# A change to a kernel

A Trainium2 kernel in Tile for eight cores. Each change is traced through the code before it is run; then its result is given, and at the end why.

## The inputs

From the reference program:

~~~python
kernel_name = 'mk_seq_preln_d1_jaxref_r4_0d9228'
~~~

The reference program's inputs, by name, type and shape, before any split over the cores:

~~~text
L0_attn_x: bfloat16 [2, 2048, 256]
L0_attn_Wq: bfloat16 [256, 256]
L0_attn_bq: bfloat16 [256]
L0_attn_Wk: bfloat16 [256, 256]
L0_attn_bk: bfloat16 [256]
L0_attn_Wv: bfloat16 [256, 256]
L0_attn_bv: bfloat16 [256]
L0_attn_Wo: bfloat16 [256, 256]
L0_attn_bo: bfloat16 [256]
L0_attn_nrope_freq: bfloat16 [1]
L0_ffn_gate_w: bfloat16 [8, 256]
L0_ffn_w_up: bfloat16 [8, 768, 256]
L0_ffn_w_down: bfloat16 [8, 256, 384]
L0_ffn_sg_gate: bfloat16 [384, 256]
L0_ffn_sg_up: bfloat16 [384, 256]
L0_ffn_sg_down: bfloat16 [256, 384]
~~~

## The kernel

This version passes the check below.

~~~python
import math
import numpy as np
from concourse import mybir
from concourse.libnrt import (
    PhysicalAddress,
    get_dma_mask_from_physical,
    logical_to_physical_core_id,
)
import concourse.bass as bass
BF = mybir.dt.bfloat16
F32 = mybir.dt.float32
U32 = mybir.dt.uint32
AF = mybir.ActivationFunctionType
ALU = mybir.AluOpType
ET = mybir.EngineType
ALL8 = ("core_a", "core_b", "hbm")
GROUPS = [list(range(8))]
EPS = 1e-5
PI_LO = 3.1415925
def input_shard_spec():
    return {
        "L0_attn_x": ("core_a", ("core_b", "hbm"), None),
        "L0_ffn_w_up": (ALL8, None, None),
        "L0_ffn_w_down": (ALL8, None, None),
    }
def rank_address(arm, rank):
    logical = arm.logical - arm.logical % 8 + rank
    phys = logical_to_physical_core_id(logical, arm.node_id_4, trn_type="TRN2")
    return PhysicalAddress.from_phys(phys, node_id=arm.node_id_4)
def send_to(cc, arm, rank, out_ap, in_ap, sem):
    pa = rank_address(arm, rank)
    mask = get_dma_mask_from_physical(arm.pa.phys, pa.phys)
    cc.remote_dma(
        out_ap,
        in_ap,
        remote_sem=sem,
        pid=pa.pnc,
        routing_id=pa.rid,
        dma_engine_mask=mask,
    )
def arrivals_at(arm, rank, senders):
    me = rank_address(arm, rank)
    return sum(bin(get_dma_mask_from_physical(rank_address(arm, r).phys, me.phys)).count("1") for r in senders)
def kernel(tc, ins, outs):
    nc = tc.nc
    x_d = ins["L0_attn_x"]
    out = outs[0]
    part = np.arange(128)
    d = part % 64
    spatial = d >= 32
    j = (d - 32) % 16
    cols = np.zeros((128, 4), np.float32)
    cols[:, 0] = np.where(spatial, -j / 16.0, 0.0)
    cols[:, 1] = np.where(spatial, 2.0 * math.pi / 2047.0 * (1 - 3e-7), 0.0)
    cols[:, 2] = np.where(d < 48, 1.0, -1.0)
    cols[:, 3] = -math.pi / 2
    cols_d = nc.inline_tensor(cols, name="rope_cols")
    off_d = nc.inline_tensor(
        np.repeat(np.arange(4, dtype=np.float32)[:, None] * 512, 128, 1), name="rope_off")
    ident_d = nc.inline_tensor(np.eye(128).astype(mybir.dt.np(BF)), name="ident")
    with (
        tc.sbuf_pool(name="const", bufs=1) as cp,
        tc.sbuf_pool(name="work", bufs=1) as wp,
        tc.psum_pool(name="ps", bufs=1) as pp,
        tc.manual_schedule(engines={ET.PE, ET.Activation, ET.DVE}),
    ):
        def big(name, dt=F32):
            w = 512 if dt == F32 else 1024
            return pp.tile([128, 2, w], dt, name=name, tag="sc", bufs=3)
        def acc_tile(name, dt=F32):
            return pp.tile([128, 512 if dt == F32 else 1024], dt, name=name, tag="acc", bufs=2)
        x_sb = cp.tile([128, 4, 256], BF, name="x_sb")
        xr = x_d[0].rearrange("(a p) e -> p a e", p=128)
        freq = cp.tile([128, 1], BF, name="freq")
        rcol = cp.tile([128, 4], F32, name="rcol")
        ident = cp.tile([128, 128], BF, name="ident_b")
        wqk = cp.tile([128, 2, 2, 256], BF, name="wqk")
        wv = cp.tile([128, 2, 256], BF, name="wv")
        wo = cp.tile([128, 2, 256], BF, name="wo")
        brow = cp.tile([1, 2, 256], BF, name="brow")
        bvc = cp.tile([128, 2], BF, name="bvc")
        bob = cp.tile([128, 256], BF, name="bob")
        gate = cp.tile([8, 256], BF, name="gate")
        raw_up = cp.tile([128, 2, 6, 256], BF, name="raw_up")
        raw_dn = cp.tile([128, 2, 2, 384], BF, name="raw_dn")
        offc = cp.tile([128, 1], F32, name="offc")
        nc.sync.dma_start(out=x_sb[:, 0:2], in_=xr[:, 0:2])
        nc.scalar.dma_start(out=freq[:], in_=ins["L0_attn_nrope_freq"][None, :].to_broadcast([128, 1]))
        nc.sync.dma_start(out=x_sb[:, 2:4], in_=xr[:, 2:4])
        nc.scalar.dma_start(out=rcol[:], in_=cols_d[:, :])
        nc.scalar.dma_start(out=ident[:], in_=ident_d[:, :])
        def load_row(i, n):
            nc.sync.dma_start(out=brow[:, i], in_=ins[n][None, :])
        def load_kp(t, n):
            nc.sync.dma_start(out=t, in_=ins[n][:, :].rearrange("(k p) e -> p k e", p=128))
        load_kp(wqk[:, 0], "L0_attn_Wk")
        load_kp(wqk[:, 1], "L0_attn_Wq")
        load_row(0, "L0_attn_bk")
        load_row(1, "L0_attn_bq")
        load_kp(wv[:], "L0_attn_Wv")
        nc.sync.dma_start(out=raw_up[:, 0], in_=ins["L0_ffn_w_up"][0].rearrange("(f p) e -> p f e", p=128))
        nc.sync.dma_start(out=raw_dn[:, 0], in_=ins["L0_ffn_w_down"][0].rearrange("(k p) f -> p k f", p=128))
        nc.sync.dma_start(out=bvc[:], in_=ins["L0_attn_bv"][:].rearrange("(k p) -> p k", p=128))
        nc.sync.dma_start(out=raw_up[:, 1, 0:3], in_=ins["L0_ffn_sg_gate"][:, :].rearrange("(f p) e -> p f e", p=128))
        nc.sync.dma_start(out=raw_up[:, 1, 3:6], in_=ins["L0_ffn_sg_up"][:, :].rearrange("(f p) e -> p f e", p=128))
        nc.sync.dma_start(out=raw_dn[:, 1], in_=ins["L0_ffn_sg_down"][:, :].rearrange("(k p) f -> p k f", p=128))
        load_kp(wo[:], "L0_attn_Wo")
        nc.sync.dma_start(out=bob[:], in_=ins["L0_attn_bo"][None, :].to_broadcast([128, 256]))
        nc.sync.dma_start(out=gate[:], in_=ins["L0_ffn_gate_w"][:, :])
        ones = cp.tile([128, 512], BF, name="ones")
        nc.vector.memset(ones[:], 1.0)
        def warm(n):
            wt = acc_tile("warm")
            for _ in range(n):
                nc.tensor.matmul(wt[:], ones[:, 0:128], ones[:], start=True, stop=True)
        warm(11)
        nc.scalar.preload_act_table(AF.Silu)
        th = cp.tile([128, 1], F32, name="th")
        nc.scalar.activation(th[:], freq[:], AF.Tanh, scale=0.5)
        mhalf = cp.tile([128, 2], F32, name="mhalf")
        pos = cp.tile([128, 512], F32, name="pos")
        iota8 = cp.tile([128, 8], F32, name="iota8")
        def rstd_of(var_ap, n, name):
            ve = wp.tile([128, n], F32, name=name + "_ve", bufs=2)
            nc.vector.tensor_scalar(ve[:], var_ap, EPS, None, ALU.add)
            r = wp.tile([128, n], F32, name=name + "_r", bufs=2)
            nc.gpsimd.tensor_tensor(r[:], ve[:], mhalf[:, 0:n], ALU.pow)
            return r
        wsw = cp.tile([128, 2, 2, 256], BF, name="wsw")
        def swap_cols(src, dst, eng):
            s = src.rearrange("p (g t c) -> p g t c", t=2, c=16)
            t = dst.rearrange("p (g t c) -> p g t c", t=2, c=16)
            eng(t[:, :, 0], s[:, :, 1])
            eng(t[:, :, 1], s[:, :, 0])
        mv = cp.tile([128, 4, 2], F32, name="mv")
        xn = cp.tile([128, 4, 256], BF, name="xn")
        xnT = cp.tile([128, 2, 512], BF, name="xnT")
        u = cp.tile([128, 512], F32, name="u")
        ua = cp.tile([128, 512], F32, name="ua")
        sin_t = cp.tile([128, 512], BF, name="sin_t")
        cos_t = cp.tile([128, 512], BF, name="cos_t")
        swap_cols(wqk[:, 0].rearrange("p k e -> p (k e)"), wsw[:, 0].rearrange("p k e -> p (k e)"), nc.scalar.copy)
        rs = []
        bsw = cp.tile([1, 2, 256], BF, name="bsw")
        base = cp.tile([128, 1], F32, name="base")
        invf = cp.tile([128, 1], F32, name="invf")
        invs = cp.tile([128, 1], F32, name="invs")
        uoff = cp.tile([128, 1], F32, name="uoff")
        with tc.manual_schedule(engines={ET.Pool}):
            nc.gpsimd.memset(mhalf[:], -0.5)
            pid = nc.gpsimd.partition_id()
            nc.gpsimd.dma_start(out=offc[:], in_=off_d[bass.ds(pid % 4, 1), :].rearrange("a p -> p a"))
            nc.gpsimd.iota(pos[:], pattern=[[1, 512]], base=0, channel_multiplier=0, allow_small_or_imprecise_dtypes=True)
            for hh in range(2):
                sts = []
                for t in (hh * 2, hh * 2 + 1):
                    st = wp.tile([128, 6], F32, name="st", bufs=4)
                    nc.vector.bn_stats(st[:], x_sb[:, t])
                    sts.append(st)
                for t in (hh * 2, hh * 2 + 1):
                    nc.vector.bn_aggr(mv[:, t], sts[t % 2][:])
                rs.append(rstd_of(mv[:, hh * 2:hh * 2 + 2, 1], 2, "ln1"))
                if hh == 0:
                    nc.vector.tensor_scalar(base[:], th[:], 1700.0, 10000.0, ALU.mult, ALU.add)
                    nc.gpsimd.tensor_tensor(invf[:], base[:], rcol[:, 0:1], ALU.pow)
            nc.gpsimd.iota(iota8[:], pattern=[[1, 8]], base=0, channel_multiplier=0, allow_small_or_imprecise_dtypes=True)
            swap_cols(wqk[:, 1].rearrange("p k e -> p (k e)"), wsw[:, 1].rearrange("p k e -> p (k e)"), nc.gpsimd.tensor_copy)
            swap_cols(brow[:, 0:2].rearrange("p a e -> p (a e)"), bsw[:].rearrange("p a e -> p (a e)"), nc.gpsimd.tensor_copy)
        bcol = cp.tile([128, 8], F32, name="bcol")
        def bias_columns():
            bps = acc_tile("bps")
            for i in range(2):
                for m in range(2):
                    c = (i * 2 + m) * 2
                    nc.tensor.matmul(bps[:, c:c + 1], brow[:, i, m * 128:(m + 1) * 128], ones[0:1, 0:1], start=True, stop=True)
                    nc.tensor.matmul(bps[:, c + 1:c + 2], bsw[:, i, m * 128:(m + 1) * 128], ones[0:1, 0:1], start=True, stop=True)
            nc.vector.tensor_copy(bcol[:], bps[:, 0:8])
        def hs(hh):
            return slice(hh * 256, hh * 256 + 256)
        def transpose_half(hh):
            r1 = rs[hh]
            tp = acc_tile("tp", BF)
            for q in range(2):
                t = hh * 2 + q
                nc.vector.tensor_scalar(xn[:, t], x_sb[:, t], mv[:, t, 0:1], r1[:, q:q + 1], ALU.subtract, ALU.mult)
                for k in range(2):
                    nc.tensor.transpose(tp[:, k * 256 + q * 128:k * 256 + (q + 1) * 128], xn[:, t, k * 128:(k + 1) * 128], ident[:])
            return tp
        def evac_half(hh, tp):
            nc.scalar.copy(xnT[:, :, hs(hh)], tp[:, 0:512].rearrange("p (k q) -> p k q", k=2))
        def cos_half(hh):
            nc.scalar.activation(cos_t[:, hs(hh)], ua[:, hs(hh)], AF.Sin, bias=rcol[:, 3:4])
        def abs_half(hh):
            nc.vector.scalar_tensor_tensor(ua[:, hs(hh)], u[:, hs(hh)], -1.0, u[:, hs(hh)], ALU.mult, ALU.max)
        kT_t = [cp.tile([128, 1024], BF, name=f"kT{s}") for s in range(4)]
        vv_t = [cp.tile([128, 1040], BF, name=f"vv{s}") for s in range(4)]
        kT = [t[:].rearrange("p (m t) -> p m t", m=2) for t in kT_t]
        vv = [t[:].rearrange("p (c h e) -> p c h e", c=4, h=4) for t in vv_t]
        qT = cp.tile([128, 2, 512], BF, name="qT")
        nc.gpsimd.memset(vv[0][:, :, :, 64:65], 1.0)
        def project(i, m, hh, ps):
            for v, w in enumerate((wqk, wsw)):
                for k in range(2):
                    nc.tensor.matmul(ps[:, v * 256:(v + 1) * 256], w[:, i, k, m * 128:(m + 1) * 128], xnT[:, k, hs(hh)], start=(k == 0), stop=(k == 1))
            return ps
        def rope(ps, i, m, hh, dst, add=nc.vector):
            c = (i * 2 + m) * 2
            ta = wp.tile([128, 256], BF, name="ta", bufs=4)
            tb = wp.tile([128, 256], BF, name="tb", bufs=4)
            nc.vector.scalar_tensor_tensor(ta[:], ps[:, 0:256], bcol[:, c:c + 1], cos_t[:, hs(hh)], ALU.add, ALU.mult)
            nc.vector.scalar_tensor_tensor(tb[:], ps[:, 256:512], bcol[:, c + 1:c + 2], sin_t[:, hs(hh)], ALU.add, ALU.mult)
            add.tensor_tensor(dst[:, hs(hh)], ta[:], tb[:], ALU.add)
        def bank(name):
            return big(name)[:, 0]
        tp0 = transpose_half(0)
        nc.vector.tensor_tensor(invs[:], invf[:], rcol[:, 1:2], ALU.mult)
        nc.vector.tensor_scalar(uoff[:], offc[:], invs[:], -PI_LO, ALU.mult, ALU.add)
        nc.vector.tensor_scalar(u[:], pos[:], invs[:], uoff[:], ALU.mult, ALU.add)
        evac_half(0, tp0)
        nc.scalar.activation(sin_t[:], u[:], AF.Sin, scale=rcol[:, 2:3])
        abs_half(0)
        cos_half(0)
        tp1 = transpose_half(1)
        bias_columns()
        abs_half(1)
        pk00 = project(0, 0, 0, bank("pk00"))
        pq00 = project(1, 0, 0, bank("pq00"))
        evac_half(1, tp1)
        cos_half(1)
        nc.scalar.preload_act_table(AF.Exp)
        rope(pk00, 0, 0, 0, kT[0][:, 0])
        rope(pq00, 1, 0, 0, qT[:, 0])
        pk01 = project(0, 0, 1, bank("pk01"))
        rope(pk01, 0, 0, 1, kT[0][:, 0])
        pq01 = project(1, 0, 1, acc_tile("pq01"))
        rope(pq01, 1, 0, 1, qT[:, 0])
        pk1 = [project(0, 1, hh, acc_tile(f"pk1{hh}")) for hh in range(2)]
        for hh in range(2):
            rope(pk1[hh], 0, 1, hh, kT[0][:, 1], nc.gpsimd)
        def own_q1():
            pq1 = [project(1, 1, hh, acc_tile(f"pq1{hh}")) for hh in range(2)]
            for hh in range(2):
                rope(pq1[hh], 1, 1, hh, qT[:, 1])
        def own_v():
            for a in range(2):
                vps = acc_tile(f"vps{a}")
                for t in (a * 2, a * 2 + 1):
                    for k in range(2):
                        nc.tensor.matmul(vps[:, (t % 2) * 256:(t % 2 + 1) * 256], xnT[:, k, t * 128:(t + 1) * 128], wv[:, k], start=(k == 0), stop=(k == 1))
                nc.vector.tensor_copy(vv[0][:, a * 2:a * 2 + 2, :, 0:64], vps[:].rearrange("p (b h e) -> p b h e", b=2, h=4))
        def exchange(bufs, stream):
            with tc.collective(replica_groups=GROUPS, shared_outs=[bufs[s][:] for s in (1, 2, 3)], sems=3, stream=stream) as cc:
                for arm in tc.SwitchCoreId([ET.Pool], n=256):
                    r = arm.logical % 8
                    for s in (1, 2, 3):
                        send_to(cc, arm, r // 4 * 4 + (r - s) % 4, bufs[s][:], bufs[0][:], cc.sems[s - 1])
                for s in (1, 2, 3):
                    cc.wait_inc(cc.sems[s - 1], 16, acquire=[bufs[s][:]])
        wt_own = cp.tile([128, 2304], BF, name="wt_own")
        wt_sh = cp.tile([128, 2304], BF, name="wt_sh")
        wt_all = cp.tile([128, 8, 2304], BF, name="wt_all")
        def tr_up(which, dst, k):
            tp = acc_tile("tw", BF) if which == 0 else big("tw", BF)[:, 0]
            for f in range(6):
                nc.tensor.transpose(tp[:, f * 128:(f + 1) * 128], raw_up[:, which, f, k * 128:(k + 1) * 128], ident[:])
            nc.vector.tensor_copy(dst[:, k * 768:(k + 1) * 768], tp[:, 0:768])
        def tr_down(which, dst):
            tp = acc_tile("tw2", BF) if which == 0 else big("tw2", BF)[:, 0]
            for f in range(3):
                for k in range(2):
                    c = (f * 2 + k) * 128
                    nc.tensor.transpose(tp[:, c:c + 128], raw_dn[:, which, k, f * 128:(f + 1) * 128], ident[:])
            nc.vector.tensor_copy(dst[:, 1536:2304], tp[:, 0:768])
        def gather_weights():
            with tc.collective(replica_groups=GROUPS, shared_outs=[wt_all[:]], sems=1, stream="w") as cc:
                inc = cc.remote_dma_broadcast_einops(wt_all[:], wt_own[:], remote_sem=cc.sems[0], repeat="R p f -> S p R f")
                cc.wait_inc(cc.sems[0], inc, acquire=[wt_all[:]])
        gateT = cp.tile([128, 2, 8], BF, name="gateT")
        def tr_gate():
            gps = big("gps", BF)[:, 0]
            for k in range(2):
                nc.tensor.transpose(gps[:, k * 8:(k + 1) * 8], gate[:, k * 128:(k + 1) * 128], ident[0:8, 0:8])
            nc.vector.tensor_copy(gateT[:].rearrange("p k e -> p (k e)"), gps[:, 0:16])
        def scores(half, m, s, c2):
            sc = big("sc")
            for kc in range(2):
                for jj in range(2):
                    nc.tensor.matmul(
                        sc[:, jj, kc * 256:(kc + 1) * 256],
                        kT[s][jj * 64:(jj + 1) * 64, m, (c2 * 2 + kc) * 128:(c2 * 2 + kc + 1) * 128],
                        qT[jj * 64:(jj + 1) * 64, m, half * 256:(half + 1) * 256],
                        start=True, stop=True)
            return sc
        def exps(sc, s):
            if s == 0:
                p = wp.tile([128, 2, 512], BF, name="p0", bufs=8)
            else:
                p = wp.tile([128, 2, 512], BF, name="p", bufs=6)
            nc.scalar.activation(p[:], sc[:], AF.Exp, scale=0.125)
            return p
        def attn_av(acc, p, m, s, c2, first, last):
            for kc in range(2):
                for jj in range(2):
                    for qt in range(2):
                        f = first and kc == 0 and jj == 0 and qt == 0
                        nc.tensor.matmul(
                            acc[:, qt, jj],
                            p[:, jj, kc * 256 + qt * 128:kc * 256 + (qt + 1) * 128],
                            vv[s][:, c2 * 2 + kc, m * 2 + jj],
                            start=f, stop=(last and kc == 1), skip_group_check=True)
        ao = [cp.tile([128, 2, 4, 64], BF, name=f"ao{h}") for h in range(2)]
        lsum = [cp.tile([128, 2, 2, 2], F32, name=f"lsum{h}") for h in range(2)]
        xb = cp.tile([128, 4, 256], F32, name="xb")
        def residual():
            bw = big("bw")[:, 0]
            for k in range(2):
                nc.tensor.matmul(bw[:, 0:256], bvc[:, k:k + 1].to_broadcast([128, 128]), wo[:, k], start=(k == 0), stop=(k == 1))
            bsum = cp.tile([128, 256], F32, name="bsum")
            nc.vector.tensor_tensor(bsum[:], bw[:, 0:256], bob[:], ALU.add)
            for t in range(4):
                nc.gpsimd.tensor_tensor(xb[:, t], x_sb[:, t], bsum[:], ALU.add)
        def normalise(half, m, acc):
            nc.vector.tensor_copy(lsum[half][:, :, m], acc[:, :, :, 64])
            rl = wp.tile([128, 2, 2, 1], F32, name="rl", bufs=2)
            nc.vector.reciprocal(rl[:, :, :, 0], lsum[half][:, :, m])
            nc.vector.tensor_tensor(ao[half][:, :, m * 2:m * 2 + 2], acc[:, :, :, 0:64], rl[:].to_broadcast([128, 2, 2, 64]), ALU.mult)
        fins = {key: cp.tile([128, 8, w], BF, name=f"fin{key[0]}{key[1]}") for key, w in (((0, 0), 512), ((1, 0), 256), ((1, 1), 256))}
        def clear_fins():
            for f in fins.values():
                nc.gpsimd.memset(f[:, 1:8], 0.0)
        class Half:
            pass
        def chain(half):
            h = Half()
            def misc(name, dt=F32):
                if half == 0:
                    return big(name, dt)[:, 0]
                return acc_tile(name, dt)
            def stage_wo_t():
                tp = misc("tp2", BF)
                for k in range(2):
                    for qt in range(2):
                        nc.tensor.transpose(tp[:, k * 256 + qt * 128:k * 256 + (qt + 1) * 128], ao[half][:, qt, k * 2:k * 2 + 2].rearrange("p h e -> p (h e)"), ident[:])
                h.aoT = wp.tile([128, 2, 256], BF, name="aoT", bufs=2)
                nc.vector.tensor_copy(h.aoT[:].rearrange("p k q -> p (k q)"), tp[:, 0:512])
            def stage_wo():
                ps = misc("ops")
                for qt in range(2):
                    o = ps[:, qt * 256:(qt + 1) * 256]
                    for k in range(2):
                        nc.tensor.matmul(o, h.aoT[:, k, qt * 128:(qt + 1) * 128], wo[:, k], start=(k == 0), stop=(k == 1))
                h.x2 = wp.tile([128, 2, 256], F32, name="x2", bufs=2)
                mv2 = wp.tile([128, 2, 2], F32, name="mv2", bufs=2)
                nc.vector.tensor_tensor(h.x2[:].rearrange("p a b -> p (a b)"), ps[:], xb[:, half * 2:half * 2 + 2].rearrange("p a b -> p (a b)"), ALU.add)
                for qt in range(2):
                    st = wp.tile([128, 6], F32, name="st", bufs=4)
                    nc.vector.bn_stats(st[:], h.x2[:, qt])
                    nc.vector.bn_aggr(mv2[:, qt], st[:])
                h.mv2, h.r2 = mv2, rstd_of(mv2[:, :, 1], 2, "ln2")
            def stage_xn():
                mv2, r2 = h.mv2, h.r2
                h.xn2 = wp.tile([128, 2, 256], BF, name="xn2", bufs=2)
                for qt in range(2):
                    nc.vector.tensor_scalar(h.xn2[:, qt], h.x2[:, qt], mv2[:, qt, 0:1], r2[:, qt:qt + 1], ALU.subtract, ALU.mult)
            def stage_xt():
                h.xT = wp.tile([128, 2, 256], BF, name="xT", bufs=2)
                tp = misc("tp3", BF)
                for k in range(2):
                    for qt in range(2):
                        nc.tensor.transpose(tp[:, k * 256 + qt * 128:k * 256 + (qt + 1) * 128], h.xn2[:, qt, k * 128:(k + 1) * 128], ident[:])
                nc.vector.tensor_copy(h.xT[:].rearrange("p k q -> p (k q)"), tp[:, 0:512])
            def stage_gate():
                lg = misc("lg")
                for qt in range(2):
                    for k in range(2):
                        nc.tensor.matmul(lg[:, qt * 8:(qt + 1) * 8], h.xT[:, k, qt * 128:(qt + 1) * 128], gateT[:, k], start=(k == 0), stop=(k == 1))
                lgs = wp.tile([128, 2, 8], F32, name="lgs", bufs=2)
                nc.vector.tensor_copy(lgs[:].rearrange("p a b -> p (a b)"), lg[:, 0:16])
                mx = wp.tile([128, 2, 8], F32, name="mx", bufs=2)
                mi = wp.tile([128, 2, 8], U32, name="mi", bufs=2)
                for qt in range(2):
                    nc.vector.max(mx[:, qt], lgs[:, qt])
                dl = wp.tile([128, 2], F32, name="dl", bufs=2)
                nc.vector.tensor_tensor(dl[:], mx[:, :, 0], mx[:, :, 1], ALU.subtract)
                h.tw = wp.tile([128, 2], F32, name="tw", bufs=2)
                h.dl = dl
                for qt in range(2):
                    nc.vector.max_index(mi[:, qt], mx[:, qt], lgs[:, qt])
                mf = wp.tile([128, 2, 2, 1], F32, name="mf", bufs=2)
                nc.vector.tensor_copy(mf[:, :, :, 0], mi[:, :, 0:2])
                oh = wp.tile([128, 2, 2, 8], F32, name="oh", bufs=2)
                nc.vector.tensor_tensor(oh[:], iota8[:, None, None, :].to_broadcast([128, 2, 2, 8]), mf[:].to_broadcast([128, 2, 2, 8]), ALU.is_equal)
                h.oh = oh
            def stage_comb():
                oh = h.oh
                nc.scalar.activation(h.tw[:], h.dl[:], AF.Tanh, scale=0.5)
                w12 = wp.tile([128, 2, 2, 1], F32, name="w12", bufs=2)
                nc.vector.tensor_scalar(w12[:, :, 0, 0], h.tw[:], 0.5, 0.5, ALU.mult, ALU.add)
                nc.vector.tensor_scalar(w12[:, :, 1, 0], h.tw[:], -0.5, 0.5, ALU.mult, ALU.add)
                nc.vector.tensor_tensor(oh[:], oh[:], w12[:].to_broadcast([128, 2, 2, 8]), ALU.mult)
                h.comb = wp.tile([128, 2, 8], BF, name="comb", bufs=2)
                nc.vector.tensor_tensor(h.comb[:], oh[:, :, 0], oh[:, :, 1], ALU.add)
                h.cbs = wp.tile([128, 8, 256], BF, name="cbs", bufs=2)
                h.xs = wp.tile([128, 8, 2, 256], BF, name="xs", bufs=2)
            def stage_cb(g):
                cb = misc("cb")
                for e in range(2):
                    for qt in range(2):
                        c = e * 256 + qt * 128
                        nc.tensor.matmul(cb[:, c:c + 128], h.comb[:, qt, g * 2 + e:g * 2 + e + 1].to_broadcast([128, 128]), ident[:], start=True, stop=True)
                nc.scalar.copy(h.cbs[:, g * 2:g * 2 + 2].rearrange("p e q -> p (e q)"), cb[:])
            def stage_xs(e):
                nc.vector.tensor_tensor(h.xs[:, e], h.xT[:], h.cbs[:, None, e].to_broadcast([128, 2, 256]), ALU.mult)
            h.wo_t, h.wo, h.xn, h.xt, h.gate, h.comb_, h.cb, h.xs_ = stage_wo_t, stage_wo, stage_xn, stage_xt, stage_gate, stage_comb, stage_cb, stage_xs
            return h
        halves = [chain(h) for h in range(2)]
        order = [(h, m, 0, c) for m in range(2) for h in range(2) for c in range(2)]
        order += [(h, m, s, c) for h in range(2) for s in (1, 2, 3) for m in range(2) for c in range(2)]
        fillers = {
            0: [own_q1],
            1: [own_v, lambda: exchange(vv_t, "v")],
            4: [lambda: tr_up(0, wt_own, 0)],
            5: [lambda: tr_up(0, wt_own, 1)],
            6: [lambda: tr_down(0, wt_own), gather_weights],
            11: [lambda: tr_up(1, wt_sh, 0)],
            13: [lambda: tr_up(1, wt_sh, 1)],
            15: [lambda: tr_down(1, wt_sh)],
            16: [tr_gate, clear_fins],
            17: [residual],
        }
        hA, hB = halves
        for k, st in ((21, hA.wo_t), (22, hA.wo), (24, hA.xn), (26, hA.xt), (27, hA.gate), (29, hA.comb_)):
            fillers.setdefault(k, []).append(st)
        LOOK = 2
        n = len(order)
        sc_q, p_q, accs = {}, {}, {}
        def emit_scores(i):
            sc_q[i] = scores(*order[i])
        own_at = {8: (0, 0, 0), 9: (0, 0, 1), 10: (0, 1, 0), 11: (0, 1, 1), 22: (1, 0, 0), 24: (1, 0, 1), 26: (1, 1, 0), 28: (1, 1, 1)}
        def emit_av(i):
            h, m, s, c = order[i]
            first = (h, m) not in accs
            if first:
                accs[(h, m)] = acc_tile("acc")[:, 0:260].rearrange("p (a b e) -> p a b e", a=2, b=2)
            last = s == 3 and c == 1
            attn_av(accs[(h, m)], p_q[i], m, s, c, first, last)
            if last:
                normalise(h, m, accs[(h, m)])
        for i in range(LOOK):
            emit_scores(i)
        exchange(kT_t, "k")
        for i in range(n):
            p_q[i] = exps(sc_q[i], order[i][2])
            if i + LOOK < n:
                emit_scores(i + LOOK)
            if i >= 1 and order[i - 1][2]:
                emit_av(i - 1)
            if i in own_at:
                h_, m_, c_ = own_at[i]
                emit_av(order.index((h_, m_, 0, c_)))
            for f in fillers.get(i, []):
                f()
        nc.scalar.preload_act_table(AF.Silu)
        dst_all = out[:, :, :].flatten_outer_dims().rearrange("(r h t p) e -> h p r t e", r=8, h=2, t=2, p=128)
        def finish(half, qts, yp):
            c0, c1 = qts[0] * 256, (qts[-1] + 1) * 256
            fin = fins[(half, qts[0])]
            nc.vector.tensor_tensor(fin[:, 0], yp[:, c0:c1], halves[half].x2[:].rearrange("p a b -> p (a b)")[:, c0:c1], ALU.add)
            with tc.collective(replica_groups=GROUPS, shared_outs=[fin[:, 1:8]], sems=1, stream=f"fin{half}{qts[0]}") as cc:
                for arm in tc.SwitchCoreId([ET.Pool], n=256):
                    r = arm.logical % 8
                    if r == 0:
                        cc.wait_entry_barrier(synchronizes=[])
                        cc.wait_inc(cc.sems[0], arrivals_at(arm, 0, range(1, 8)), acquire=[fin[:, 1:8]])
                    else:
                        send_to(cc, arm, 0, fin[:, r], fin[:, 0], cc.sems[0])
            for i, t in enumerate(qts):
                nc.sync.dma_start(out=dst_all[half][:, :, t], in_=fin[:, :, i * 256:(i + 1) * 256])
        def weights(e):
            return wt_sh[:] if e == 0 else wt_all[:, e - 1]
        def plain(h, es):
            us = [(h, e, f, 0, 256) for e in es for f in range(3)]
            return [us[i:i + 2] for i in range(0, len(us), 2)]
        groups = plain(0, [0]) + plain(0, range(1, 9)) + plain(1, range(5))
        for q in range(2):
            for e in range(5, 9):
                groups.append([(1, e, f, q * 128, 128) for f in range(3)])
        yps = {}
        def up(group):
            gu = big("gu")
            guf = gu[:].rearrange("p a b -> p (a b)")
            wd = group[0][4]
            ng = len(group)
            for b, (h, e, f, q0, _) in enumerate(group):
                w = weights(e)
                hf = halves[h]
                for part_ in range(2):
                    for k in range(2):
                        c0 = k * 768 + part_ * 384 + f * 128
                        o0 = b * 2 * wd + part_ * wd
                        xin = hf.xT[:, k, q0:q0 + wd] if part_ == 0 or e == 0 else hf.xs[:, e - 1, k, q0:q0 + wd]
                        nc.tensor.matmul(guf[:, o0:o0 + wd], w[:, c0:c0 + 128], xin, start=(k == 0), stop=(k == 1))
            v = guf[:, 0:ng * 2 * wd].rearrange("p (b g q) -> p b g q", b=ng, g=2)
            s = wp.tile([128, 512], BF, name="s", bufs=4)
            hh = wp.tile([128, 512], BF, name="h", bufs=4)
            sv = s[:, 0:ng * wd].rearrange("p (b q) -> p b q", b=ng)
            hv = hh[:, 0:ng * wd].rearrange("p (b q) -> p b q", b=ng)
            nc.scalar.activation(sv, v[:, :, 0], AF.Silu)
            nc.vector.tensor_tensor(hv, sv, v[:, :, 1], ALU.mult)
            return hv
        def down(group, hv):
            for b, (h, e, f, q0, wd) in enumerate(group):
                if h not in yps:
                    yps[h] = acc_tile("yp")
                w = weights(e)
                for qt in range(q0 // 128, (q0 + wd) // 128):
                    c0 = qt * 128 - q0
                    nc.tensor.matmul(yps[h][:, qt * 256:(qt + 1) * 256], hv[:, b, c0:c0 + 128], w[:, 1536 + f * 256:1536 + (f + 1) * 256],
                                     start=(e == 0 and f == 0 and qt == 0), stop=(e == 8 and f == 2), skip_group_check=True)
            h, e, f, q0, wd = group[-1]
            if (e, f) == (8, 2):
                finish(h, list(range(q0 // 128, (q0 + wd) // 128)), yps[h])
        steps = {
            0: [lambda: hA.xs_(1)],
            1: [lambda: hA.xs_(2), lambda: hA.cb(2), hB.wo_t],
            2: [lambda: hA.xs_(3), hB.wo],
            3: [lambda: hA.xs_(4), lambda: hA.cb(3)],
            4: [lambda: hA.xs_(5), hB.xn],
            5: [lambda: hA.xs_(6), hB.xt],
            6: [lambda: hA.xs_(7), hB.gate],
            7: [hB.comb_],
            8: [lambda: hB.cb(0)],
            9: [lambda: hB.cb(1), lambda: hB.xs_(0), lambda: hB.xs_(1)],
            10: [lambda: hB.cb(2), lambda: hB.xs_(2), lambda: hB.xs_(3)],
            11: [lambda: hB.cb(3), lambda: hB.xs_(4), lambda: hB.xs_(5)],
            12: [lambda: hB.xs_(6), lambda: hB.xs_(7)],
        }
        hv = {}
        hv[0] = up(groups[0])
        emit_av(n - 1)
        hA.cb(0)
        hv[1] = up(groups[1])
        hA.xs_(0)
        hA.cb(1)
        for i, g in enumerate(groups):
            if i + 2 < len(groups):
                hv[i + 2] = up(groups[i + 2])
            for st in steps.get(i, []):
                st()
            down(g, hv[i])
~~~

## The check

Each version is built for the chip and then run in the instruction-level simulator with its race detector on. The run must end, and the outputs must be finite and agree with the reference within bounds. A version can fail by a data race, a semaphore race, a deadlock, NaN or inf, wrong values, a read of memory that it has not written, or a refusal by the build. The simulator fills memory that was never written with NaN and refuses most reads of bytes that still belong to an earlier tile. Tile gives a tile its slot at its first write; tiles of one tag take their slots in the order in which the code first writes them, while other ready work may be reordered; a deadlock over slots is found when the kernel is built. The race detector takes semaphore waits and drains, with what follows from them, as order. Queue order serves between TensorE's matmuls and transposes, except in the row-tile case below; on another engine it does not order a compute instruction's write after an earlier compute instruction's read, whatever the distance. It also counts as data races, when nothing orders them, two engines on one PSUM bank and 32-partition quadrant, reads included; two matmuls from different row tiles of one tiling mode into one bank and quadrant; and two Pool instructions in which different Q7 cores both read or both write the same 16 partitions, the cores being counted from each operand's start partition. A wait on an engine's compute instruction covers its earlier compute instructions. Most reads of SBUF or PSUM bytes last written under another tensor's name are refused, padding included.

## Change 1, to the kernel above

~~~diff
--- before.py
+++ after.py
@@ -164,8 +164,8 @@
                     nc.vector.tensor_scalar(base[:], th[:], 1700.0, 10000.0, ALU.mult, ALU.add)
                     nc.gpsimd.tensor_tensor(invf[:], base[:], rcol[:, 0:1], ALU.pow)
             nc.gpsimd.iota(iota8[:], pattern=[[1, 8]], base=0, channel_multiplier=0, allow_small_or_imprecise_dtypes=True)
+            swap_cols(brow[:, 0:2].rearrange("p a e -> p (a e)"), bsw[:].rearrange("p a e -> p (a e)"), nc.gpsimd.tensor_copy)
             swap_cols(wqk[:, 1].rearrange("p k e -> p (k e)"), wsw[:, 1].rearrange("p k e -> p (k e)"), nc.gpsimd.tensor_copy)
-            swap_cols(brow[:, 0:2].rearrange("p a e -> p (a e)"), bsw[:].rearrange("p a e -> p (a e)"), nc.gpsimd.tensor_copy)
         bcol = cp.tile([128, 8], F32, name="bcol")
         def bias_columns():
             bps = acc_tile("bps")
@@ -188,10 +188,6 @@
             return tp
         def evac_half(hh, tp):
             nc.scalar.copy(xnT[:, :, hs(hh)], tp[:, 0:512].rearrange("p (k q) -> p k q", k=2))
-        def cos_half(hh):
-            nc.scalar.activation(cos_t[:, hs(hh)], ua[:, hs(hh)], AF.Sin, bias=rcol[:, 3:4])
-        def abs_half(hh):
-            nc.vector.scalar_tensor_tensor(ua[:, hs(hh)], u[:, hs(hh)], -1.0, u[:, hs(hh)], ALU.mult, ALU.max)
         kT_t = [cp.tile([128, 1024], BF, name=f"kT{s}") for s in range(4)]
         vv_t = [cp.tile([128, 1040], BF, name=f"vv{s}") for s in range(4)]
         kT = [t[:].rearrange("p (m t) -> p m t", m=2) for t in kT_t]
@@ -201,46 +197,60 @@
         def project(i, m, hh, ps):
             for v, w in enumerate((wqk, wsw)):
                 for k in range(2):
-                    nc.tensor.matmul(ps[:, v * 256:(v + 1) * 256], w[:, i, k, m * 128:(m + 1) * 128], xnT[:, k, hs(hh)], start=(k == 0), stop=(k == 1))
+                    nc.tensor.matmul(ps[v], w[:, i, k, m * 128:(m + 1) * 128], xnT[:, k, hs(hh)], start=(k == 0), stop=(k == 1))
             return ps
-        def rope(ps, i, m, hh, dst, add=nc.vector):
+        def rope(ps, i, m, cs, dst, add=None, act=False):
             c = (i * 2 + m) * 2
-            ta = wp.tile([128, 256], BF, name="ta", bufs=4)
-            tb = wp.tile([128, 256], BF, name="tb", bufs=4)
-            nc.vector.scalar_tensor_tensor(ta[:], ps[:, 0:256], bcol[:, c:c + 1], cos_t[:, hs(hh)], ALU.add, ALU.mult)
-            nc.vector.scalar_tensor_tensor(tb[:], ps[:, 256:512], bcol[:, c + 1:c + 2], sin_t[:, hs(hh)], ALU.add, ALU.mult)
-            add.tensor_tensor(dst[:, hs(hh)], ta[:], tb[:], ALU.add)
+            n = cs.stop - cs.start
+            ta = wp.tile([128, 512], BF, name="ta", bufs=4)
+            tb = wp.tile([128, 512], BF, name="tb", bufs=4)
+            for v, (t, tab) in enumerate(((ta, cos_t), (tb, sin_t))):
+                if act:
+                    pa = wp.tile([128, 512], BF, name="pa", bufs=4)
+                    nc.scalar.activation(pa[:, 0:n], ps[v], AF.Identity, bias=bcol[:, c + v:c + v + 1])
+                    nc.vector.tensor_tensor(t[:, 0:n], pa[:, 0:n], tab[:, cs], ALU.mult)
+                else:
+                    nc.vector.scalar_tensor_tensor(t[:, 0:n], ps[v], bcol[:, c + v:c + v + 1], tab[:, cs], ALU.add, ALU.mult)
+            def final():
+                (add or nc.vector).tensor_tensor(dst[:, cs], ta[:, 0:n], tb[:, 0:n], ALU.add)
+            return final
+        def two(ps):
+            return ps[:, 0:256], ps[:, 256:512]
         def bank(name):
             return big(name)[:, 0]
         tp0 = transpose_half(0)
         nc.vector.tensor_tensor(invs[:], invf[:], rcol[:, 1:2], ALU.mult)
         nc.vector.tensor_scalar(uoff[:], offc[:], invs[:], -PI_LO, ALU.mult, ALU.add)
         nc.vector.tensor_scalar(u[:], pos[:], invs[:], uoff[:], ALU.mult, ALU.add)
+        nc.vector.scalar_tensor_tensor(ua[:], u[:], -1.0, u[:], ALU.mult, ALU.max)
         evac_half(0, tp0)
         nc.scalar.activation(sin_t[:], u[:], AF.Sin, scale=rcol[:, 2:3])
-        abs_half(0)
-        cos_half(0)
+        nc.scalar.activation(cos_t[:], ua[:], AF.Sin, bias=rcol[:, 3:4])
         tp1 = transpose_half(1)
+        warm(2)
+        pk00 = project(0, 0, 0, two(bank("pk00")))
         bias_columns()
-        abs_half(1)
-        pk00 = project(0, 0, 0, bank("pk00"))
-        pq00 = project(1, 0, 0, bank("pq00"))
+        pq00 = project(1, 0, 0, two(bank("pq00")))
         evac_half(1, tp1)
-        cos_half(1)
         nc.scalar.preload_act_table(AF.Exp)
-        rope(pk00, 0, 0, 0, kT[0][:, 0])
-        rope(pq00, 1, 0, 0, qT[:, 0])
-        pk01 = project(0, 0, 1, bank("pk01"))
-        rope(pk01, 0, 0, 1, kT[0][:, 0])
-        pq01 = project(1, 0, 1, acc_tile("pq01"))
-        rope(pq01, 1, 0, 1, qT[:, 0])
-        pk1 = [project(0, 1, hh, acc_tile(f"pk1{hh}")) for hh in range(2)]
-        for hh in range(2):
-            rope(pk1[hh], 0, 1, hh, kT[0][:, 1], nc.gpsimd)
+        f0 = rope(pk00, 0, 0, hs(0), kT[0][:, 0])
+        f1 = rope(pq00, 1, 0, hs(0), qT[:, 0])
+        f0()
+        f1()
+        pk01 = project(0, 0, 1, two(bank("pk01")))
+        pq01 = project(1, 0, 1, two(acc_tile("pq01")))
+        f0 = rope(pk01, 0, 0, hs(1), kT[0][:, 0], act=True)
+        f0()
+        f1 = rope(pq01, 1, 0, hs(1), qT[:, 0])
+        f1()
+        def own_k1():
+            for hh in range(2):
+                rope(project(0, 1, hh, two(acc_tile(f"pk1{hh}"))), 0, 1, hs(hh), kT[0][:, 1], nc.gpsimd)()
         def own_q1():
-            pq1 = [project(1, 1, hh, acc_tile(f"pq1{hh}")) for hh in range(2)]
+            pq1 = big("pq1")
             for hh in range(2):
-                rope(pq1[hh], 1, 1, hh, qT[:, 1])
+                project(1, 1, hh, (pq1[:, 0, hs(hh)], pq1[:, 1, hs(hh)]))
+            rope((pq1[:, 0], pq1[:, 1]), 1, 1, slice(0, 512), qT[:, 1], act=True)()
         def own_v():
             for a in range(2):
                 vps = acc_tile(f"vps{a}")
@@ -325,9 +335,6 @@
             nc.vector.reciprocal(rl[:, :, :, 0], lsum[half][:, :, m])
             nc.vector.tensor_tensor(ao[half][:, :, m * 2:m * 2 + 2], acc[:, :, :, 0:64], rl[:].to_broadcast([128, 2, 2, 64]), ALU.mult)
         fins = {key: cp.tile([128, 8, w], BF, name=f"fin{key[0]}{key[1]}") for key, w in (((0, 0), 512), ((1, 0), 256), ((1, 1), 256))}
-        def clear_fins():
-            for f in fins.values():
-                nc.gpsimd.memset(f[:, 1:8], 0.0)
         class Half:
             pass
         def chain(half):
@@ -417,15 +424,16 @@
         order = [(h, m, 0, c) for m in range(2) for h in range(2) for c in range(2)]
         order += [(h, m, s, c) for h in range(2) for s in (1, 2, 3) for m in range(2) for c in range(2)]
         fillers = {
-            0: [own_q1],
-            1: [own_v, lambda: exchange(vv_t, "v")],
+            0: [own_k1, lambda: exchange(kT_t, "k")],
+            1: [own_q1],
+            2: [own_v, lambda: exchange(vv_t, "v")],
             4: [lambda: tr_up(0, wt_own, 0)],
             5: [lambda: tr_up(0, wt_own, 1)],
             6: [lambda: tr_down(0, wt_own), gather_weights],
             11: [lambda: tr_up(1, wt_sh, 0)],
             13: [lambda: tr_up(1, wt_sh, 1)],
             15: [lambda: tr_down(1, wt_sh)],
-            16: [tr_gate, clear_fins],
+            16: [tr_gate],
             17: [residual],
         }
         hA, hB = halves
@@ -448,7 +456,6 @@
                 normalise(h, m, accs[(h, m)])
         for i in range(LOOK):
             emit_scores(i)
-        exchange(kT_t, "k")
         for i in range(n):
             p_q[i] = exps(sc_q[i], order[i][2])
             if i + LOOK < n:
~~~

### Trace

1. The diff, hunk by hunk.
   - Pool: the `bsw` swap now precedes the `wsw[:, 1]` swap.
   - `cos_half` and `abs_half` go. `ua` and `cos_t` are made at 512 columns.
   - `project` writes `ps[v]`. `rope` takes a column slice, widens `ta`/`tb` to 512, adds tag `pa` (bufs 4, ScalarE `Identity`) and returns `final`.
   - Prologue: `warm(2)` takes a tile of tag "acc". `bias_columns` moves behind `pk00`.
   - `own_k1` becomes filler 0, with `exchange(kT_t, "k")` after it. `own_q1` moves to 1 on one "sc" tile of two banks, and `own_v` with its exchange to 2.
   - `clear_fins` is deleted, definition and call. It touched `fins[...][:, 1:8]`.

2. Pool swaps. One reads `brow` and writes `bsw`; the other reads `wqk[:, 1]` and writes `wsw[:, 1]`. The tensors are disjoint and every operand starts at partition 0, so each Q7 core stays on its own partitions. Both are written before `bias_columns` and `pq00`, their first readers.

3. Is `ua` complete before `cos_t` reads it? `nc.vector.scalar_tensor_tensor(ua[:], u[:], -1.0, u[:], ...)` stands after the write of all 512 columns of `u`, and the `Sin` over `ua[:]` follows it. Values equal those of the two halves.

4. Tag "acc", two slots: warm, tp0, tp1, warm2, bps, pq01. Can PE block for ever?
   - warm2 needs one of the earlier slots. In strict rotation that is tp0's, freed by `evac_half(0, tp0)`, already issued.
   - bps would, in strict rotation, need tp1's slot, whose reader `evac_half(1, tp1)` is written later, on ScalarE. That evacuation waits for the tp1 transposes, which precede bps on PE, and for `sin_t` and `cos_t`, which need `u` and `ua`, ahead of tp1's work on VectorE. Nothing there waits on bps, so no cycle forms. If warm2's slot is taken instead, its accesses are earlier PE work.
   - pq01 needs the evacuated tp1 or the copied bps; both readers are already issued.

5. Tag "sc", three slots: pk00, pq00, pk01, then sc0, sc1, sc2, sc3, pq1, sc4. At i=0 sc2 takes pk01's slot after its two `Identity` reads. At i=1 `exps` of sc1 is issued, sc3 takes sc0's slot, and pq1 takes sc1's. At i=2 `exps` of sc2 is issued and sc4 takes its slot. ScalarE order is exps(1), the two `pa` reads of pq1, exps(2); PE reaches pq1 needing only exps(1). No cycle here either.

6. Is `own_q1` sound in PSUM? For hh=0 and 1, `project` writes 256 columns of bank v with `start=(k == 0)`. The second half's start clears the bank's bits, not its data, as the Trainium skill's PSUM page states; the first half's group is complete by then. The read `rope((pq1[:, 0], pq1[:, 1]), ...)` comes after both, on ScalarE only. All matmuls use 128 rows, so no row tiles mix.

7. Readers of the moved tensors. `scores` first uses m=1 at order index 4, emitted at i=2. `own_k1` ran at i=0 and `own_q1` at i=1, so `kT[0][:, 1]` and `qT[:, 1]` are written. Index 2 (half 1, m=0), emitted at i=0, has `pq01` behind it. The first AV over `vv[0]` is at i=8; `own_v` is at 2. The k exchange is emitted after both halves of `own_k1`, so its source `kT[0]` is complete.

8. `pa`: four tiles in all (pk01 two, pq1 two), bufs 4. `Identity` takes a [128, 1] fp32 bias from `bcol`, PSUM in, bf16 SBUF out, which is legal. The multiply has two SBUF inputs at partition 0. The activation page names identity among the cheap functions of every set, so the preloaded Exp set serves.

9. SBUF bytes per partition, small tiles padded to 32.
   - Const: through `brow`, `bob` and `gate` 8192; `raw_up`+`raw_dn` 9216; `ones` 1024; `pos` 2048; `wsw` 2048; `xn`+`xnT` 4096; `u`+`ua` 4096; sin+cos 2048; `bsw` 1024; kT 8192; vv 8320; `qT` 2048; weight tiles 46080; `ao` 2048; `xb` 4096; `bsum` 1024; `fins` 16384; `ident` 256; small 512. Sum 122752.
   - Work: p0 16384, p 12288, ta+tb 8192, pa 4096, s+h 8192, aoT 2048, x2 4096, xn2 2048, xT 2048, cbs 8192, xs 16384, small 1472. Sum 85440.

10. `clear_fins`. Which lines write `fin[:, 1:8]` now? `finish` writes `fin[:, 0]` locally. Rank r≠0 executes `send_to(cc, arm, 0, fin[:, r], fin[:, 0], cc.sems[0])`, whose destination lies on rank 0. Thus rank 0 gets slots 1 to 7 remotely, seven senders, and waits for them.
    - On rank 3, say, nothing arrives: no arm sends to rank 3, and its arm has no `wait_inc`. Its seven slots have no writer.
    - Yet `nc.sync.dma_start(out=dst_all[half][:, :, t], in_=fin[:, :, i * 256:(i + 1) * 256])` is outside the `SwitchCoreId` arms and runs on every core over all eight slots.
    - For half 0 (w=512, qts 0 and 1) it is met at the first `finish`, twice; later for keys (1, 0) and (1, 1).

11. Does anything else close this? `shared_outs=[fin[:, 1:8]]` declares the region but moves no bytes on ranks 1 to 7. The const pool has one buffer per name and no other tile covers those bytes. Before, `nc.gpsimd.memset(f[:, 1:8], 0.0)` filled them with zeros; that was the only local writer. The Trainium skill does not say that a DMA source may be unwritten, and the memory holds the NaN fill. The NaN also goes into the output of ranks 1 to 7.

12. Ranking. The slots, banks, space and order of steps 2 to 9 close. The certain fault is step 10: on seven of eight cores the output DMA reads seven eighths of `fin` that no instruction wrote. It is met as a read of never-written memory, with NaN in those cores' outputs as its second face. The remaining doubt is whether ranks other than 0 are inspected, and under which of the two names it is reported. The forecast is a failure by reading unwritten memory.

Verdict before the run: it reads memory that it has not written, or goes out of bounds (chance of passing: 14 in 100).

### Result

The version read memory that it had not written, or went out of bounds.

~~~text
concourse.bass_interp.WorkerFailure: Worker process crashed during simulation: 2 (exit code 1), 3 (exit code 1), 4 (exit code 1), 5 (exit code 1), 6 (exit code 1), 7 (exit code 1), 8 (exit code 1)
Worker 2 raised RuntimeError: Attempt to read data for sbuf tensor fin00_308 (id: 75) accessed memory that's partially uninitialized
(The other workers' errors are in this exception's `raised`, and on stderr.)
~~~

## Trying a fix

Step 10 found this fault: `fin00_308` is the tile of `fins[(0, 0)]`, and workers 2 to 8 are likely ranks 1 to 7, whose `fin[:, 1:8]` has no writer. Restoring `clear_fins` supplies one before the unchanged output DMA, for all three tiles.

~~~diff
--- before.py
+++ after.py
@@ -336,4 +336,7 @@
             nc.vector.tensor_tensor(ao[half][:, :, m * 2:m * 2 + 2], acc[:, :, :, 0:64], rl[:].to_broadcast([128, 2, 2, 64]), ALU.mult)
         fins = {key: cp.tile([128, 8, w], BF, name=f"fin{key[0]}{key[1]}") for key, w in (((0, 0), 512), ((1, 0), 256), ((1, 1), 256))}
+        def clear_fins():
+            for f in fins.values():
+                nc.gpsimd.memset(f[:, 1:8], 0.0)
         class Half:
             pass
@@ -434,5 +437,5 @@
             13: [lambda: tr_up(1, wt_sh, 1)],
             15: [lambda: tr_down(1, wt_sh)],
-            16: [tr_gate],
+            16: [tr_gate, clear_fins],
             17: [residual],
         }
~~~

The three memsets write slots 1 to 7 of every `fins` tile on every core, so both output DMAs of the first `finish` and those of the later two read written bytes. On rank 0 the sends still land after the collective's entry barrier, as in the passing kernel. No space is added. The remaining risk is a race or wrong value in the reordered prologue that the early crash hid; steps 2 to 8 argue against one. Chance of passing: 88 in 100.

The patched version passed the check.

The run confirms that with the memsets back no unwritten byte is read, and that the race and value checks pass; the patched version was not run on a chip. The patch cures the fault. It gives up one part of the change, the removal of `clear_fins`, and keeps the rest. Both hunks ran together, and the definition does nothing without its filler. Limiting the output DMA to rank 0 would be another place, untested.

## Why change 1 failed

The rule that decides the case comes from the check: the simulator fails most reads of memory that was never written, the output DMA's here among them. Waiting cannot stand in for a write, since a count padded at the join moves no bytes. In the first kernel `nc.gpsimd.memset(f[:, 1:8], 0.0)` in `clear_fins` protected the same output DMA.

On a chip (not run) ranks 1 to 7 would copy leftover SBUF bytes to their own `out`. Whether that harms depends on which ranks' outputs are used, which is not printed.

The trace in hindsight. Step 10 decided it, by asking which lines still write `fin[:, 1:8]` on a rank other than 0. Step 9's sums recount: 122752 + 85440 = 208192, about 4,600 under about 212,800.

Step 4 is false in "pq01 needs the evacuated tp1 or the copied bps": in its own strict rotation of two slots (warm, tp0, tp1, warm2, bps, pq01), pq01 takes the slot of warm2, a tile that only PE touched. No cycle follows. Step 6's "All matmuls use 128 rows" holds for `own_q1`; `scores` uses 64-row slices.

Step 12's doubt whether ranks other than 0 are inspected is settled: they are. The NaN that step 11 expects in the output was not observed, since the read itself was refused. The patched version's pass bears out that the slots, banks, space and order of steps 2 to 9 hide no second fault that this check finds.

To carry over. When a change deletes a memset of a buffer that remote sends fill, list the writers of each slot on every rank, and compare them with reads that stand outside the per-rank arms.
